# A change to a kernel

A Trainium2 kernel in raw Bass. Each change is traced through the code before it is run; then its result is given, and at the end why.

## The inputs

From the reference program:

~~~python
kernel_name = 'mk_flamingo_gated_d1_seqx_r4_4fb9d1'
~~~

The reference program's inputs, by name, type and shape:

~~~text
x: float32 [4, 1024, 256]
ctx_1024: float32 [4, 154, 256]
mask_BxS2_bk0: bool [4, 154]
g_xattn: float32 [1]
g_ffn: float32 [1]
L0_xattn_W_Q: float32 [256, 256]
L0_xattn_b_Q: float32 [256]
L0_xattn_W_K: float32 [256, 256]
L0_xattn_b_K: float32 [256]
L0_xattn_W_V: float32 [256, 256]
L0_xattn_b_V: float32 [256]
L0_xattn_W_O: float32 [256, 256]
L0_xattn_b_O: float32 [256]
L0_ffn_w_gate: int32 [768, 256]
L0_ffn_w_up: int32 [768, 256]
L0_ffn_w_down: int32 [256, 768]
~~~

## The kernel

This version passes the check below. Parts that the changes do not touch are left out, as marked.

~~~python
from contextlib import ExitStack
import concourse.bass as bass
from concourse import mybir
ALU = mybir.AluOpType
ACT = mybir.ActivationFunctionType
AX = mybir.AxisListType
F32 = mybir.dt.float32
F16 = mybir.dt.float16
I32 = mybir.dt.int32
U8 = mybir.dt.uint8
P = 128
EPS = 1e-5
WEIGHT_SCALE = 1.0 / 127.0
BATCH, SEQ, DIM = 4, 1024, 256
KEYS = 154
HEADS = 16
DH = DIM // HEADS
HIDDEN = 768
CHUNK = 512
TILES = CHUNK // P
CHUNKS = BATCH * SEQ // CHUNK
PER_BATCH = SEQ // CHUNK
DT = DIM // P
HT = HIDDEN // P
PAIRS = HEADS // 2
GROUPS = PAIRS // 2
PAIR_KEYS = 2 * KEYS
HALF_PAIRS = PAIRS // DT
ROWS = 103
TILE_ROWS = [ROWS, ROWS, PAIR_KEYS - 2 * ROWS]
SPLIT = KEYS - ROWS
ST_PER_GROUP = 2 * len(TILE_ROWS)
ST_PER_CHUNK = GROUPS * ST_PER_GROUP
PV_PARTS = [(0, 0), (1, 1), (1, 0), (2, 1)]
QK_SCALE = 16.0
MASK_ROW = 3 * 32
MAX_ROW = P - 2
MASK_ONE = 32768.0
MAX_UNIT = 4096.0
EXP_SCALE = 1.0 / (QK_SCALE * QK_SCALE * DH ** 0.5)
NARROW_MAX = 127.0
# ... lines 42 to 48 stand in the diff
    out_rows = out.rearrange("b (n p) d -> p (b n) d", p=P)
    with ExitStack() as ctx:
        def sb(name, shape, dtype=F32, stack=ctx):
            return stack.enter_context(nc.sbuf_tensor(name, shape, dtype))
        def sem(name, stack=ctx):
            return stack.enter_context(nc.semaphore(name))
        x_sb = sb("x_sb", [P, CHUNKS * TILES, DIM])
# ... lines 56 to 58 left out
        wi_d = sb("wi_d", [P, HT, DIM], I32)
        stats = sb("stats", [P, TILES, 6])
        mean_var = sb("mean_var", [P, TILES, 2])
        var_eps = sb("var_eps", [P, TILES])
        minus_half = sb("minus_half", [P, TILES])
        eps = sb("eps", [P, TILES])
        rstd = sb("rstd", [P, TILES])
# ... lines 66 to 71 left out
        with ExitStack() as att_stack:
            attention(nc, att_stack, sb, sem, x_rows, x_sb, ident, ffn_gate, wi_gu, wi_d, stats,
# ... lines 74 to 87 left out
def inverse_deviation(pool, n, stats_done, pool_step, var_eps, mean_var, eps, minus_half, rstd):
    pool.wait_ge(stats_done, n + 1)
    pool.tensor_tensor(var_eps[:], mean_var[:, :, 1], eps[:], ALU.add).then_inc(pool_step, 1)
    pool.wait_ge(pool_step, 2 * n + 1)
    pool.tensor_tensor(rstd[:], var_eps[:], minus_half[:], ALU.pow).then_inc(pool_step, 1)
def row_stats(dve, n, x_sb, stats, mean_var, stats_step, stats_done, normed, waiter):
    if not first(n):
        dve.wait_ge(normed, n)
    for t in range(TILES):
        last = dve.bn_stats(stats[:, t, :], x_sb[:, (TILES * n + t) % (TILES * CHUNKS), :])
    last.then_inc(stats_step, 1)
    dve.wait_ge(stats_step, n + 1)
    dve.tensor_copy(waiter[:], stats[:, 0, 0:1])
    for t in range(TILES):
        last = dve.bn_aggr(mean_var[:, t, :], stats[:, t, :])
    last.then_inc(stats_done, 1)
def normalise_rows(dve, n, x_sb, xh, mean_var, rstd, pool_step, xt_psum, normed):
    dve.wait_ge(pool_step, 2 * n + 2)
    if not first(n):
        dve.wait_ge(xt_psum, DT * n)
    for t in range(TILES):
        last = dve.tensor_scalar(xh[:, t, :], x_sb[:, TILES * n + t, :], mean_var[:, t, 0:1],
                                 rstd[:, t:t + 1], ALU.subtract, ALU.mult)
    last.then_inc(normed, 1)
def attention(nc, st, sb, sem, x_rows, x_sb, ident, ffn_gate, wi_gu, wi_d, stats, mean_var, var_eps,
              eps, minus_half, rstd, xh, xh_t, weights_loaded, w_gu16, w_d16, narrow_flag, ctx_t, mask, g_xattn, g_ffn,
              w_q, b_q, w_k, b_k, w_v, b_v, w_o, b_o, w_gate_t, w_up_t, w_down_t):
    def a_sb(name, shape, dtype=F32):
        return sb(name, shape, dtype, st)
    def a_sem(name):
        return sem(name, st)
    wq = a_sb("wq", [P, DT, DIM])
    wk = a_sb("wk", [P, DT, DIM])
    wv = a_sb("wv", [P, DT, DIM])
# ... lines 122 to 128 stand in the diff
    ctx2 = a_sb("ctx2", [P, DT, BATCH, 2, KEYS])
    mask_u8 = a_sb("mask_u8", [P, BATCH, KEYS], U8)
    mask_f = a_sb("mask_f", [P, BATCH, KEYS])
    some_valid = a_sb("some_valid", [P, BATCH])
    mask_row = a_sb("mask_row", [P, BATCH, KEYS], F16)
    mask_ones = a_sb("mask_ones", [P, CHUNK], F16)
    unit_row = a_sb("unit_row", [P, KEYS], F16)
    q_scratch = nc.dram_tensor("q_scratch", (2, 2, DIM, CHUNK), F16).ap()
    k_scratch = nc.dram_tensor("k_scratch", (2, DIM, BATCH * KEYS), F16).ap()
# ... lines 138 to 147 stand in the diff
    q_stack = a_sb("q_stack", [P, 2, PAIRS, CHUNK], F16)
    waiter = a_sb("waiter", [P, 1])
    neg_max = a_sb("neg_max", [P, TILES, HEADS])
    neg_max_t = a_sb("neg_max_t", [HEADS, CHUNK], F16)
# ... lines 152 to 155 left out
    probs = a_sb("probs", [P, 2 * ST_PER_GROUP, CHUNK])
    ou = a_sb("ou", [P, 2, CHUNK])
    rec = a_sb("rec", [P, 2, TILES, 4])
    att = a_sb("att", [P, TILES, DIM])
    att_t = a_sb("att_t", [P, DT, CHUNK])
    def bank(name):
        return st.enter_context(nc.psum_tensor(name, [P, 512], F32))
    work = [bank(f"work{i}") for i in range(2)]
    mx_bank = [bank(f"mx_bank{i}") for i in range(3)]
    st_bank = [bank(f"st_bank{i}") for i in range(2)]
    pv_bank = bank("pv_bank")
    k_params = a_sem("k_params")
    q_params = a_sem("q_params")
    v_params = a_sem("v_params")
# ... lines 170 to 183 stand in the diff
    k_psum = a_sem("k_psum")
    k_step = a_sem("k_step")
# ... lines 186 to 194 stand in the diff
    centred = a_sem("centred")
    normed = a_sem("normed")
    residual_ready = a_sem("residual_ready")
    xt_psum = a_sem("xt_psum")
    xt_sb = a_sem("xt_sb")
    q_psum = a_sem("q_psum")
    q_hi_done = a_sem("q_hi_done")
    q_lo_done = a_sem("q_lo_done")
    q_hi_bounced = [a_sem(f"q_hi_bounced{t}") for t in range(DT)]
    q_lo_bounced = [a_sem(f"q_lo_bounced{t}") for t in range(DT)]
    q_stacked = [a_sem(f"q_stacked{t}") for t in range(DT)]
    mx_psum = a_sem("mx_psum")
    mx_reduced = a_sem("mx_reduced")
# ... lines 208 to 223 left out
    at_sb = a_sem("at_sb")
    o_psum = a_sem("o_psum")
    x1_done = a_sem("x1_done")
# ... lines 227 to 232 stand in the diff
    def all_chunks(engine, chunk):
        with engine.Fori(0, BATCH - 1) as b:
            for j in range(PER_BATCH):
                chunk(b * PER_BATCH + j, b, j)
        for j in range(PER_BATCH):
            chunk((BATCH - 1) * PER_BATCH + j, BATCH - 1, j)
    def max_place(m):
        half, rest = divmod(m, TILES * HALF_PAIRS)
        t, p = divmod(rest, HALF_PAIRS)
        return t, half * HALF_PAIRS + p
    def peeled(b):
        return isinstance(b, int)
    with nc.Block() as block:
        @block.sync
# ... lines 247 to 279 stand in the diff
                    sp.dma_start(q_stack[MAX_ROW + r:MAX_ROW + r + 1, parity, :, :],
                                 neg_max_t[r:HEADS:2, :]).then_inc(max_stacked, 16)
            def next_v(c, b, g):
# ... lines 283 to 323 stand in the diff
            def chunk(c, b, j):
                moves_v = j == PER_BATCH - 1 and not peeled(b)
                if moves_v:
# ... lines 327 to 331 left out
                    next_v(c, b, GROUPS - 1)
                if not peeled(b):
                    stack_q(c + 2, j)
# ... lines 335 to 382 stand in the diff
            pool.tensor_copy(w_d16[:], wi_d[:]).then_inc(w_converted, 1)
            with pool.Fori(0, CHUNKS - 3) as c:
                prepare(c + 3)
            inverse_deviation(pool, CHUNKS, stats_done, pool_step, var_eps, mean_var, eps, minus_half, rstd)
            normalise_x(CHUNKS)
        @block.scalar
        def _(act):
            act.sem_inc(exp_done, CREDIT["exp_done"])
            act.sem_inc(pv_sb, CREDIT["pv_sb"])
# ... lines 392 to 395 left out
            def xt_copy(n, t):
                act.wait_ge(xt_psum, DT * n + t + 1)
                if not first(n):
                    act.wait_ge(q_psum, DT * n)
                act.copy(xh_t[:, t, :], mx_bank[1 + t][:, :]).then_inc(xt_sb, 1)
            def q_copy(n, t):
                act.wait_ge(q_psum, DT * n + t + 1)
                if not first(n):
                    act.wait_ge(q_hi_bounced[t], 16 * n)
                act.activation(q_hi[:, t, :], work[t][:, :], ACT.Identity, bias=bq[:, t:t + 1]).then_inc(q_hi_done, 1)
            def exp_tile(c, i):
                act.wait_ge(st_psum, ST_PER_CHUNK * c + i + 1)
                if i % ST_PER_GROUP == 0:
                    act.wait_ge(pv_psum, GROUPS * c + (i // ST_PER_GROUP - 1 + CREDIT["pv_psum"]))
                n = TILE_ROWS[i % 3]
                act.activation(probs[0:n, i % (2 * ST_PER_GROUP), :], st_bank[i % 2][0:n, :], ACT.Exp,
                               scale=EXP_SCALE).then_inc(exp_done, 1)
            def pv_copy(c, g):
                act.wait_ge(pv_psum, GROUPS * c + (g + 1 + CREDIT["pv_psum"]))
                act.wait_ge(nt_psum, GROUPS * c + (g - 1 + CREDIT["nt_psum"]))
                act.copy(ou[:, g % 2, :], pv_bank[:, :]).then_inc(pv_sb, 1)
            def at_copy(c, t):
                act.wait_ge(at_psum, DT * c + (t + 1 + CREDIT["at_psum"]))
                act.wait_ge(o_psum, 2 * c + CREDIT["o_psum"])
                act.copy(att_t[:, t, :], (work[1], mx_bank[2])[t][:, :]).then_inc(at_sb, 1)
            def prepare_q(n):
                for t in range(DT):
# ... lines 423 to 437 stand in the diff
                for g in range(1, GROUPS):
                    for i in range(ST_PER_GROUP):
                        exp_tile(c, ST_PER_GROUP * g + i)
# ... lines 441 to 443 left out
                if not peeled(b):
                    for t in range(DT):
                        xt_copy(c + 2, t)
# ... lines 447 to 464 left out
        def _(dve):
            dve.sem_inc(mx_reduced, CREDIT["mx_reduced"])
            dve.sem_inc(x1_done, CREDIT["x1_done"])
            def chunk_stats(n):
# ... lines 469 to 475 stand in the diff
            dve.tensor_reduce(some_valid[:], mask_f[:], AX.X, ALU.min).then_inc(mask_step, 1)
            dve.wait_ge(mask_step, 2)
            dve.tensor_scalar(some_valid[:], some_valid[:], -QK_SCALE, QK_SCALE, ALU.mult, ALU.add).then_inc(mask_step, 1)
            dve.wait_ge(mask_step, 3)
            for b in range(BATCH):
# ... lines 481 to 488 stand in the diff
                        last = dve.tensor_scalar(k_f[:, t, 2 * half + b, :],
                                                 st_bank[half][:, b * KEYS:b * KEYS + KEYS], bk[:, t:t + 1],
                                                 some_valid[:, 2 * half + b:2 * half + b + 1], ALU.add, ALU.mult)
                    last.then_inc(k_step, 1)
                dve.wait_ge(k_step, 3 * t + 2)
# ... lines 494 to 532 stand in the diff
                    dve.wait_ge(mxt_psum, n)
                dve.wait_ge(mx_psum, MX * n + m + 1)
                dve.tensor_reduce(neg_max[:, t, 2 * p:2 * p + 2],
                                  mx_bank[m % 3][:, 0:PAIR_KEYS].rearrange("q (r k) -> q r k", r=2),
                                  AX.X, ALU.max, negate=True).then_inc(mx_reduced, 1)
            def max_copy(n):
# ... lines 539 to 541 left out
                dve.tensor_scalar(neg_max_t[:, :], mx_bank[0][0:HEADS, :], 1.0 / MAX_UNIT, None,
                                  ALU.mult).then_inc(mxt_sb, 1)
            def normalise(c, g):
                src = nt_bank[g][:, :].rearrange("q (t h e d) -> q t h e d", t=TILES, h=4, e=2)
                dve.wait_ge(nt_psum, GROUPS * c + (g + 1 + CREDIT["nt_psum"]))
                dve.reciprocal(rec[:, g % 2], src[:, :, :, 1, 0]).then_inc(rec_done, 1)
                dve.wait_ge(rec_done, GROUPS * c + g + 1)
                dve.wait_ge(at_psum, DT * c + CREDIT["at_psum"])
                dst = att[:, :, 4 * DH * g:4 * DH * (g + 1)].rearrange("q t (h d) -> q t h d", h=4)
                dve.tensor_tensor(dst, src[:, :, :, 0, :], rec[:, g % 2].unsqueeze(3).broadcast_to([P, TILES, 4, DH]),
                                  ALU.mult).then_inc(att_done, 1)
            def residual(c, u):
                dve.wait_ge(o_psum, 2 * c + (u + 1 + CREDIT["o_psum"]))
                dve.wait_ge(residual_ready, c + 1)
# ... lines 556 to 571 stand in the diff
                if last_chunk:
                    dve.wait_ge(weights_loaded, 48)
                    dve.tensor_reduce(w_top[:, 0:1], wi_gu[:].rearrange("p t w n -> p (t w n)"), AX.X,
# ... lines 575 to 578 left out
                    dve.tensor_scalar(w_wide[:], w_top[:], NARROW_MAX, None, ALU.is_gt).then_inc(wide_found, 1)
# ... lines 580 to 587 left out
                    if g >= 2:
                        normalise(c, g - 2)
                if not last_chunk:
# ... lines 591 to 596 stand in the diff
                normalise(c, 3)
                for u in range(2):
# ... lines 599 to 601 left out
        def _(pe):
            pe.sem_inc(pv_psum, CREDIT["pv_psum"])
            pe.sem_inc(nt_psum, CREDIT["nt_psum"])
            pe.sem_inc(at_psum, CREDIT["at_psum"])
            pe.sem_inc(o_psum, CREDIT["o_psum"])
            def x_transposes(n, t):
                if t == 0:
                    pe.wait_ge(normed, n + 1)
                for i in range(TILES):
                    last = pe.transpose(mx_bank[1 + t][:, P * i:P * i + P], xh[:, i, P * t:P * t + P], ident[:])
                last.then_inc(xt_psum, 1)
            def q_project(n, t):
                pe.wait_ge(xt_sb, DT * n + DT)
                for k in range(DT):
                    last = pe.matmul(work[t][:, :], wq[:, k, P * t:P * t + P], xh_t[:, k, :],
                                     start=(k == 0), stop=(k == DT - 1))
                last.then_inc(q_psum, 1)
            def max_scores(n, b, parity, m):
                t, p = max_place(m)
                if m % (MX // DT) == 0:
                    pe.wait_ge(q_stacked[m // (MX // DT)], 16 * STACK_DMAS * (n + 1))
                    if m == 0 and not first(n):
                        pe.wait_ge(mxt_sb, n)
# ... lines 625 to 631 stand in the diff
                    last = pe.transpose(mx_bank[0][0:HEADS, P * i:P * i + P], neg_max[:, i, :], ident[:])
                last.then_inc(mxt_psum, 1)
            def scores(c, b, parity, i):
                if i == 0:
                    pe.wait_ge(max_stacked, 16 * 2 * (c + 1))
# ... lines 637 to 643 stand in the diff
                    pe.wait_ge(exp_done, ST_PER_CHUNK * c + (ST_PER_GROUP * (g + 1) + CREDIT["exp_done"]))
                    pe.wait_ge(v_ready[g], 16 * b + 16)
                    pe.wait_ge(pv_sb, GROUPS * c + (g + CREDIT["pv_sb"]))
                for p in range(2):
                    for part in (2 * second, 2 * second + 1):
                        tile, r = PV_PARTS[part]
                        at = 32 * (2 * p + r)
                        last = pe.matmul(
                            pv_bank[at:at + 32, :],
                            v_cur[:, 2 * g + p, part, :, :].rearrange("k e d -> k (e d)"),
                            probs[:, (ST_PER_GROUP * g + 3 * p + tile) % (2 * ST_PER_GROUP), :],
                            start=not second, stop=bool(second))
                if second:
                    last.then_inc(pv_psum, 1)
            def norm_transposes(c, g):
                pe.wait_ge(pv_sb, GROUPS * c + (g + 1 + CREDIT["pv_sb"]))
                for i in range(TILES):
                    last = pe.transpose(nt_bank[g][:, P * i:P * i + P], ou[:, g % 2, P * i:P * i + P], ident[:])
                last.then_inc(nt_psum, 1)
            def att_transposes(c, t):
                pe.wait_ge(att_done, GROUPS * c + 2 * t + 2)
                for i in range(TILES):
                    last = pe.transpose((work[1], mx_bank[2])[t][:, P * i:P * i + P], att[:, i, P * t:P * t + P], ident[:])
                last.then_inc(at_psum, 1)
            def out_project(c, u, k):
                if k:
                    pe.wait_ge(at_sb, DT * c + DT)
                for i in range(2):
                    q0 = P * (2 * u + i)
                    last = pe.matmul(work[u][:, DIM * i:DIM * i + DIM], att_t[:, k, q0:q0 + P], wo[:, k, :],
                                     start=(k == 0 and i == 0), stop=bool(k), skip_group_check=True)
                if k:
                    last.then_inc(o_psum, 1)
            def v_project(b):
# ... lines 678 to 691 stand in the diff
                    for k in range(DT):
# ... lines 693 to 723 stand in the diff
                for g in range(1, GROUPS):
                    if last_chunk and g == 2:
# ... lines 726 to 729 left out
                    m0, m1 = MX_STEPS[g - 1], MX_STEPS[g]
                    order = list(range(m0, m1))
                    def maxes(count):
                        for _ in range(count):
                            if order and not last_chunk:
                                max_scores(n, nb, nj, order.pop(0))
# ... lines 736 to 746 left out
                    if g >= 2:
                        pe.wait_ge(x1_done, 2 * c + (g - 3 + CREDIT["x1_done"]))
# ... lines 749 to 789 left out
def feed_forward(nc, st, sb, sem, out_rows, x_sb, ident, ffn_gate, wi_gu, wi_d, stats, mean_var,
# ... lines 791 to 801 left out
    def bank(name):
        return st.enter_context(nc.psum_tensor(name, [P, 512], F32))
# ... lines 804 to 809 left out
    stats_done = f_sem("f_stats_done")
    pool_step = f_sem("f_pool_step")
    normed = f_sem("f_normed")
    xt_psum = f_sem("f_xt_psum")
    xt_sb = f_sem("f_xt_sb")
# ... lines 815 to 863 left out
            def chunk_stats(n):
                row_stats(dve, n, x_sb, stats, mean_var, stats_step, stats_done, normed, waiter)
            def chunk_norm(n):
                normalise_rows(dve, n, x_sb, xh, mean_var, rstd, pool_step, xt_psum, normed)
# ... lines 868 to 932 left out
def feed_forward_narrow(nc, st, sb, sem, out_rows, x_sb, ident, ffn_gate, w_gu, w_d, stats, mean_var,
# ... lines 934 to 946 left out
    def bank(name):
        return st.enter_context(nc.psum_tensor("n_" + name, [P, 512], F32))
# ... lines 949 to 954 left out
    stats_done = f_sem("stats_done")
    pool_step = f_sem("pool_step")
# ... lines 957 to 976 left out
    with nc.Block() as block:
# ... lines 978 to 1023 left out
            def chunk_stats(n):
                row_stats(dve, n, x_sb, stats, mean_var, stats_step, stats_done, normed, waiter)
            def chunk_norm(n):
                normalise_rows(dve, n, x_sb, xh, mean_var, rstd, pool_step, xt_psum, normed)
# ... lines 1028 to 1069 left out
        def _(pe):
# ... lines 1071 to 1088 left out
            def down(c, parity, u):
                pe.wait_ge(h_lo_done, HT * c + HT)
                pe.wait_ge(y_done, 2 * c + (u - 1 + Y_CREDIT))
                for i in range(2):
                    q0 = P * (2 * u + i)
                    for h in range(HT):
                        for part in (h_hi, h_lo):
                            last = pe.matmul(down_bank[u][:, DIM * i:DIM * i + DIM], part[:, parity, h, q0:q0 + P],
                                             w_d[:, h, :], start=(h == 0 and part is h_hi),
                                             stop=(h == HT - 1 and part is h_lo))
                last.then_inc(down_psum, 1)
# ... lines 1100 to 1114 left out
def kernel(**inputs):
# ... lines 1116 to 1121 left out
    laid_out = {
        "x": a["x"],
        "ctx_t": ctx.reshape(-1, ctx.shape[-1]).T,
        "mask": a["mask_BxS2_bk0"],
        "g_xattn": a["g_xattn"],
# ... lines 1127 to 1133 stand in the diff
        "w_down_t": a["L0_ffn_w_down"].T,
    }
    nc = _bacc.Bacc("TRN2", target_bir_lowering=False, num_devices=1)
# ... lines 1137 to 1145 left out
~~~

## The check

Each version is built for the chip and then run in the instruction-level simulator with its race detector on. The run must end, and the outputs must be finite and agree with the reference within bounds. A version can fail by a data race, a semaphore race, a deadlock, NaN or inf, wrong values, a read of memory that it has not written, or a refusal by the build. The simulator fills memory that was never written with NaN and refuses most reads of bytes that still belong to an earlier tile. The race detector takes semaphore waits and drains, with what follows from them, as order. Queue order serves between TensorE's matmuls and transposes, except in the row-tile case below; on another engine it does not order a compute instruction's write after an earlier compute instruction's read, whatever the distance. It also counts as data races, when nothing orders them, two engines on one PSUM bank and 32-partition quadrant, reads included; two matmuls from different row tiles of one tiling mode into one bank and quadrant; and two Pool instructions in which different Q7 cores both read or both write the same 16 partitions, the cores being counted from each operand's start partition. A wait on an engine's compute instruction covers its earlier compute instructions. Most reads of SBUF or PSUM bytes last written under another tensor's name are refused, padding included.

## Change 1, to the kernel above

~~~diff
--- before.py
+++ after.py
@@ -42,7 +42,8 @@
 X_SCALE = 1024.0
 HIDDEN_SCALE = 0.25
 STACK_DMAS = 3
-K_STACK_DMAS = 3 * 2 + BATCH + 3
+K_STACK_DMAS = 3 * 2
+FIXED_ROW_DMAS = 3
 def flamingo_block(nc, x, ctx_t, mask, g_xattn, g_ffn, w_q, b_q, w_k, b_k, w_v, b_v, w_o, b_o,
                    w_gate_t, w_up_t, w_down_t, out):
     x_rows = x.rearrange("b (n p) d -> p (b n) d", p=P)
@@ -122,7 +123,8 @@
     wo = a_sb("wo", [P, DT, DIM])
     bq = a_sb("bq", [P, DT])
     bk = a_sb("bk", [P, DT])
-    bv = a_sb("bv", [P, DIM])
+    bv = a_sb("bv", [P, DT])
+    bv_wide = a_sb("bv_wide", [P, DT, P])
     bo = a_sb("bo", [P, DIM])
     gates = a_sb("gates", [P, 2])
     att_gate = a_sb("att_gate", [P, 1])
@@ -138,10 +140,9 @@
     k_f = a_sb("k_f", [P, DT, BATCH, KEYS])
     k_hi = a_sb("k_hi", [P, DT, BATCH, KEYS], F16)
     k_lo = a_sb("k_lo", [P, DT, BATCH, KEYS], F16)
-    k_stack = a_sb("k_stack", [P, BATCH, PAIRS, PAIR_KEYS], F16)
+    k_stack = a_sb("k_stack", [P, DT, BATCH, HALF_PAIRS, PAIR_KEYS], F16)
     v_all = a_sb("v_all", [P, BATCH, PAIRS, 4, 2, DH])
     v_cur = a_sb("v_cur", [P, PAIRS, 4, 2, DH])
-    v_mid = a_sb("v_mid", [P, DIM])
     head_rows = a_sb("head_rows", [P, 2])
     q_hi = a_sb("q_hi", [P, DT, CHUNK], F16)
     q_lo = a_sb("q_lo", [P, DT, CHUNK], F16)
@@ -170,14 +171,21 @@
     o_params = a_sem("o_params")
     mask_loaded = a_sem("mask_loaded")
     gate_params = a_sem("gate_params")
-    bv_loaded = a_sem("bv_loaded")
     x_first = a_sem("x_first")
     x_second = a_sem("x_second")
+    x_third = a_sem("x_third")
     x_rest = a_sem("x_rest")
     pool_init = a_sem("pool_init")
+    k_zeroed = a_sem("k_zeroed")
     zeroed = a_sem("zeroed")
+    fixed_values = a_sem("fixed_values")
+    fixed_rows = a_sem("fixed_rows")
+    mask_rows = a_sem("mask_rows")
+    v_fixed = a_sem("v_fixed")
     params_ready = a_sem("params_ready")
     wo_ready = a_sem("wo_ready")
+    bv_ready = a_sem("bv_ready")
+    bo_psum = a_sem("bo_psum")
     bo_ready = a_sem("bo_ready")
     gates_tanh = a_sem("gates_tanh")
     mask_step = a_sem("mask_step")
@@ -186,9 +194,8 @@
     k_split = a_sem("k_split")
     v_psum = a_sem("v_psum")
     v_step = a_sem("v_step")
-    v_done = a_sem("v_done")
-    k_bounced = a_sem("k_bounced")
-    k_stacked = a_sem("k_stacked")
+    k_bounced = [a_sem(f"k_bounced{t}") for t in range(DT)]
+    k_stacked = [a_sem(f"k_stacked{t}") for t in range(DT)]
     stats_done = a_sem("stats_done")
     stats_step = a_sem("stats_step")
     pool_step = a_sem("pool_step")
@@ -227,6 +234,7 @@
     nt_bank = [work[0], work[1], work[0], mx_bank[1]]
     v_banks = [st_bank[0], st_bank[1], pv_bank]
     MX = TILES * PAIRS
+    Q1_LOW_AT = (25, 29)
     MX_STEPS = [0, 10, 21, MX]
     CREDIT = {"mx_reduced": 3, "exp_done": 2, "pv_psum": 2, "pv_sb": 2, "nt_psum": 2, "at_psum": DT,
               "o_psum": 2, "x1_done": 2}
@@ -247,33 +255,32 @@
         def _(sp):
             rows = lambda w: w.rearrange("(t p) n -> p t n", p=P)
             keys_t = rows(ctx_t).rearrange("p t (b k) -> p t b k", b=BATCH)
+            wide = lambda v: v.rearrange("(a n) -> a n", a=1)
+            sp.dma_start(x_sb[:, 0:TILES, :], x_rows[:, 0:TILES, :]).then_inc(x_first, 16)
             sp.dma_start(wk[:], rows(w_k)).then_inc(k_params, 16)
             for t in range(DT):
                 sp.dma_start(ctx2[:, t, :, 0, :], keys_t[:, t]).then_inc(k_params, 16)
             sp.dma_start(bk[:], b_k).then_inc(k_params, 16)
-            sp.dma_start(x_sb[:, 0:TILES, :], x_rows[:, 0:TILES, :]).then_inc(x_first, 16)
             sp.dma_start(wq[:], rows(w_q)).then_inc(q_params, 16)
             sp.dma_start(bq[:], b_q).then_inc(q_params, 16)
-            for t in range(DT):
-                sp.dma_start(ctx2[:, t, :, 1, :], keys_t[:, t]).then_inc(v_params, 16)
-            sp.dma_start(wv[:], rows(w_v)).then_inc(v_params, 16)
+            sp.dma_start(x_sb[:, TILES:2 * TILES, :], x_rows[:, TILES:2 * TILES, :]).then_inc(x_second, 16)
+            def bounce_q(n, parity, i, t):
+                part, done, bounced = ((q_hi, q_hi_done, q_hi_bounced), (q_lo, q_lo_done, q_lo_bounced))[i]
+                sp.wait_ge(done, DT * n + t + 1)
+                sp.dma_start(q_scratch[parity, i, P * t:P * t + P, :], part[:, t, :]).then_inc(bounced[t], 16)
+            def stack_half(n, parity, t):
+                for block_row, i, bounced in ((0, 0, q_hi_bounced), (32, 0, q_hi_bounced), (64, 1, q_lo_bounced)):
+                    sp.wait_ge(bounced[t], 16 * n + 16)
+                    sp.dma_start(q_stack[block_row:block_row + 32, parity, HALF_PAIRS * t:HALF_PAIRS * (t + 1), :],
+                                 q_scratch[parity, i, P * t:P * t + P, :].rearrange("(a d) n -> d a n", d=32)
+                                 ).then_inc(q_stacked[t], 16)
             def stack_q(n, parity):
-                def bounce(i, t):
-                    part, done, bounced = ((q_hi, q_hi_done, q_hi_bounced), (q_lo, q_lo_done, q_lo_bounced))[i]
-                    sp.wait_ge(done, DT * n + t + 1)
-                    sp.dma_start(q_scratch[parity, i, P * t:P * t + P, :], part[:, t, :]).then_inc(bounced[t], 16)
-                def stack(t):
-                    for block_row, i, bounced in ((0, 0, q_hi_bounced), (32, 0, q_hi_bounced), (64, 1, q_lo_bounced)):
-                        sp.wait_ge(bounced[t], 16 * n + 16)
-                        sp.dma_start(q_stack[block_row:block_row + 32, parity, HALF_PAIRS * t:HALF_PAIRS * (t + 1), :],
-                                     q_scratch[parity, i, P * t:P * t + P, :].rearrange("(a d) n -> d a n", d=32)
-                                     ).then_inc(q_stacked[t], 16)
-                bounce(0, 0)
-                bounce(1, 0)
-                bounce(0, 1)
-                stack(0)
-                bounce(1, 1)
-                stack(1)
+                bounce_q(n, parity, 0, 0)
+                bounce_q(n, parity, 1, 0)
+                bounce_q(n, parity, 0, 1)
+                stack_half(n, parity, 0)
+                bounce_q(n, parity, 1, 1)
+                stack_half(n, parity, 1)
             def stack_max(n, parity):
                 sp.wait_ge(mxt_sb, n + 1)
                 for r in range(2):
@@ -283,41 +290,50 @@
                 sp.wait_ge(pv_psum, GROUPS * c + (g + 1 + CREDIT["pv_psum"]))
                 sp.dma_start(v_cur[0:ROWS, 2 * g:2 * g + 2, :, :, :],
                              v_all[0:ROWS, b + 1, 2 * g:2 * g + 2, :, :, :]).then_inc(v_ready[g], 16)
-            sp.wait_ge(k_split, DT)
-            for i, part in enumerate((k_hi, k_lo)):
-                sp.dma_start(k_scratch[i].rearrange("(t p) n -> p t n", p=P),
-                             part[:].rearrange("p t b k -> p t (b k)")).then_inc(k_bounced, 16)
-            sp.wait_ge(pool_init, 4)
-            sp.wait_ge(k_bounced, 32)
-            for block_row, i in ((0, 0), (32, 1), (64, 0)):
+            def bounce_k(t):
+                sp.wait_ge(k_split, t + 1)
+                for i, part in enumerate((k_hi, k_lo)):
+                    sp.dma_start(k_scratch[i, P * t:P * t + P, :],
+                                 part[:, t].rearrange("p b k -> p (b k)")).then_inc(k_bounced[t], 16)
+            def stack_k(t, block_row, i):
+                sp.wait_ge(k_bounced[t], 32)
+                sp.wait_ge(k_zeroed, 1)
                 for r in range(2):
                     row = block_row + DH * r
-                    sp.dma_start(k_stack[row:row + DH, :, :, r * KEYS:r * KEYS + KEYS],
-                                 k_scratch[i].rearrange("(a r d) (b k) -> r d b a k", r=2, d=DH, k=KEYS)[r]
-                                 ).then_inc(k_stacked, 16)
-            sp.wait_ge(mask_step, 4)
-            for b in range(BATCH):
-                sp.dma_start(k_stack[MASK_ROW:MASK_ROW + 1, b, :, :].rearrange("q a (r k) -> q (a r) k", r=2),
-                             mask_row[0:1, b, :].unsqueeze(1).broadcast_to([1, HEADS, KEYS])).then_inc(k_stacked, 16)
-            sp.wait_ge(pool_init, 8)
-            sp.wait_ge(zeroed, 1)
-            for r in range(2):
-                sp.dma_start(k_stack[MAX_ROW + r:MAX_ROW + r + 1, :, :, r * KEYS:r * KEYS + KEYS]
-                             .rearrange("q b a k -> q (b a) k"),
-                             unit_row[0:1, :].unsqueeze(1).broadcast_to([1, BATCH * PAIRS, KEYS])).then_inc(k_stacked, 16)
-            sp.dma_start(q_stack[MASK_ROW:MASK_ROW + 1, :, :, :].rearrange("q s a n -> q (s a) n"),
-                         mask_ones[0:1, :].unsqueeze(1).broadcast_to([1, 2 * PAIRS, CHUNK])).then_inc(k_stacked, 16)
-            stack_q(0, 0)
-            sp.dma_start(x_sb[:, TILES:2 * TILES, :], x_rows[:, TILES:2 * TILES, :]).then_inc(x_second, 16)
+                    for_pairs = k_scratch[i, P * t:P * t + P, :].rearrange("(a r d) (b k) -> r d b a k", r=2, d=DH, k=KEYS)
+                    sp.dma_start(k_stack[row:row + DH, t, :, :, r * KEYS:r * KEYS + KEYS],
+                                 for_pairs[r]).then_inc(k_stacked[t], 16)
+            bounce_k(0)
+            for t in range(DT):
+                sp.dma_start(ctx2[:, t, :, 1, :], keys_t[:, t]).then_inc(v_params, 16)
+            sp.dma_start(wv[:], rows(w_v)).then_inc(v_params, 16)
+            stack_k(0, 0, 0)
+            stack_k(0, 64, 0)
+            bounce_q(0, 0, 0, 0)
+            bounce_q(0, 0, 1, 0)
+            stack_k(0, 32, 1)
+            bounce_k(1)
+            stack_half(0, 0, 0)
+            bounce_q(0, 0, 0, 1)
+            bounce_q(0, 0, 1, 1)
+            for block_row, i in ((0, 0), (32, 1), (64, 0)):
+                stack_k(1, block_row, i)
+            stack_half(0, 0, 1)
             sp.dma_start(wo[:], rows(w_o)).then_inc(o_params, 16)
-            sp.wait_ge(v_step, 2 + 4)
-            sp.wait_ge(v_done, 2)
+            sp.dma_start(bv[:], b_v).then_inc(o_params, 16)
+            for g, gate in enumerate((g_xattn, g_ffn)):
+                sp.dma_start(gates[:, g:g + 1], wide(gate).broadcast_to([P, 1])).then_inc(gate_params, 16)
+            sp.dma_start(bo[:], wide(b_o).broadcast_to([P, DIM])).then_inc(gate_params, 16)
+            sp.dma_start(x_sb[:, 2 * TILES:3 * TILES, :], x_rows[:, 2 * TILES:3 * TILES, :]).then_inc(x_third, 16)
+            sp.wait_ge(v_step, 4)
+            sp.wait_ge(v_fixed, 4)
+            sp.wait_ge(zeroed, 2)
             for g in range(GROUPS):
                 sp.dma_start(v_cur[0:ROWS, 2 * g:2 * g + 2, :, :, :],
                              v_all[0:ROWS, 0, 2 * g:2 * g + 2, :, :, :]).then_inc(v_ready[g], 16)
             stack_q(1, 1)
             stack_max(0, 0)
-            sp.dma_start(x_sb[:, 2 * TILES:, :], x_rows[:, 2 * TILES:, :]).then_inc(x_rest, 16)
+            sp.dma_start(x_sb[:, 3 * TILES:, :], x_rows[:, 3 * TILES:, :]).then_inc(x_rest, 16)
             sp.dma_start(wi_gu[:, :, 0, :], rows(w_gate_t)).then_inc(weights_loaded, 16)
             sp.dma_start(wi_gu[:, :, 1, :], rows(w_up_t)).then_inc(weights_loaded, 16)
             sp.dma_start(wi_d[:], rows(w_down_t)).then_inc(weights_loaded, 16)
@@ -335,48 +351,74 @@
             all_chunks(sp, chunk)
         @block.gpsimd
         def _(pool):
-            wide = lambda v: v.rearrange("(a n) -> a n", a=1)
             pool.dma_start(mask_u8[:], mask.unsqueeze(0).broadcast_to([P, BATCH, KEYS])).then_inc(mask_loaded, 16)
-            pool.dma_start(gates[:, 0:1], wide(g_xattn).broadcast_to([P, 1])).then_inc(gate_params, 16)
-            pool.dma_start(gates[:, 1:2], wide(g_ffn).broadcast_to([P, 1])).then_inc(gate_params, 16)
-            pool.dma_start(bv[:], wide(b_v).broadcast_to([P, DIM])).then_inc(bv_loaded, 16)
-            pool.dma_start(bo[:], wide(b_o).broadcast_to([P, DIM])).then_inc(gate_params, 16)
             pool.memset(ident[:], 0.0).then_inc(pool_init, 1)
             pool.memset(minus_half[:], -0.5).then_inc(pool_init, 1)
             pool.memset(eps[:], EPS).then_inc(pool_init, 1)
-            pool.memset(k_stack[:].rearrange("p b a k -> p (b a k)").bitcast(mybir.dt.uint32), 0).then_inc(pool_init, 1)
-            pool.wait_ge(pool_init, 4)
+            pool.wait_ge(pool_init, 3)
             pool.affine_select(out=ident[:], in_=ident[:], compare_op=ALU.not_equal, fill=1.0, base=0,
                                pattern=[[-1, P]], channel_multiplier=1).then_inc(pool_init, 1)
+            pool.memset(k_stack[:].rearrange("p t b a k -> p (t b a k)").bitcast(mybir.dt.uint32), 0).then_inc(k_zeroed, 1)
+            inverse_deviation(pool, 0, stats_done, pool_step, var_eps, mean_var, eps, minus_half, rstd)
+            pool.memset(q_stack[96:P, :, :, :].rearrange("p s a n -> p (s a n)").bitcast(mybir.dt.uint32), 0).then_inc(zeroed, 1)
+            pool.memset(unit_row[:], MAX_UNIT).then_inc(fixed_values, 1)
+            pool.memset(mask_ones[:], MASK_ONE).then_inc(fixed_values, 1)
+            pool.wait_ge(fixed_values, 2)
+            pool.wait_ge(k_zeroed, 1)
+            for r in range(2):
+                pool.dma_start(k_stack[MAX_ROW + r:MAX_ROW + r + 1, :, :, :, r * KEYS:r * KEYS + KEYS]
+                               .rearrange("q t b a k -> q (t b a) k"),
+                               unit_row[0:1, :].unsqueeze(1).broadcast_to([1, BATCH * PAIRS, KEYS])).then_inc(fixed_rows, 16)
+            pool.wait_ge(zeroed, 1)
+            pool.dma_start(q_stack[MASK_ROW:MASK_ROW + 1, :, :, :].rearrange("q s a n -> q (s a) n"),
+                           mask_ones[0:1, :].unsqueeze(1).broadcast_to([1, 2 * PAIRS, CHUNK])).then_inc(fixed_rows, 16)
             pool.memset(head_rows[:], 1.0).then_inc(pool_init, 1)
             pool.memset(ones_col[:], 1.0)
-            pool.memset(unit_row[:], MAX_UNIT).then_inc(pool_init, 1)
-            pool.memset(mask_ones[:], MASK_ONE).then_inc(pool_init, 1)
-            pool.wait_ge(pool_init, 6)
+            pool.wait_ge(pool_init, 5)
             pool.affine_select(out=head_rows[:, 0:1], in_=head_rows[:, 0:1], compare_op=ALU.is_gt, fill=0.0,
                                base=SPLIT, pattern=[[0, 1]], channel_multiplier=-1).then_inc(pool_init, 1)
             pool.affine_select(out=head_rows[:, 1:2], in_=head_rows[:, 1:2], compare_op=ALU.is_ge, fill=0.0,
                                base=-SPLIT, pattern=[[0, 1]], channel_multiplier=1).then_inc(pool_init, 1)
+            for b in range(BATCH):
+                last = pool.memset(v_all[96:P, b, :, 3, 0, :], 0.0)
+            last.then_inc(v_fixed, 1)
             def normalise_x(n):
-                pool.wait_ge(x_rest, 16)
+                pool.wait_ge({1: x_second, 2: x_third}.get(n, x_rest) if isinstance(n, int) else x_rest, 16)
                 pool.wait_ge(pool_step, 2 * n + 2)
                 pool.wait_ge(xt_psum, DT * n)
                 rows_n = x_sb[:, bass.ds(TILES * (0 if isinstance(n, int) and n == CHUNKS else n), TILES), :]
                 pool.tensor_tensor(xh[:], rows_n,
                                    mean_var[:, :, 0:1].broadcast_to([P, TILES, DIM]), ALU.subtract).then_inc(centred, 1)
-                pool.wait_ge(centred, n - 1)
+                pool.wait_ge(centred, n)
                 pool.tensor_tensor(xh[:], xh[:], rstd[:].unsqueeze(2).broadcast_to([P, TILES, DIM]),
                                    ALU.mult).then_inc(normed, 1)
-            def prepare(n):
-                inverse_deviation(pool, n, stats_done, pool_step, var_eps, mean_var, eps, minus_half, rstd)
-                if not (isinstance(n, int) and n < 2):
-                    normalise_x(n)
+            def add_bias(n):
                 pool.wait_ge(bo_ready, 1)
                 pool.wait_ge(normed, n + 1)
                 rows_n = x_sb[:, bass.ds(TILES * n, TILES), :]
                 pool.tensor_tensor(rows_n, rows_n, bo[:].unsqueeze(1).broadcast_to([P, TILES, DIM]), ALU.add).then_inc(residual_ready, 1)
-            prepare(0)
-            prepare(1)
+            def prepare(n):
+                inverse_deviation(pool, n, stats_done, pool_step, var_eps, mean_var, eps, minus_half, rstd)
+                normalise_x(n)
+                add_bias(n)
+            inverse_deviation(pool, 1, stats_done, pool_step, var_eps, mean_var, eps, minus_half, rstd)
+            normalise_x(1)
+            for b in range(BATCH):
+                last = pool.memset(v_all[:, b, :, :, 1, :], 1.0)
+            last.then_inc(v_fixed, 1)
+            pool.wait_ge(v_fixed, 2)
+            for part, (tile, r) in enumerate(PV_PARTS):
+                if tile == 1:
+                    for b in range(BATCH):
+                        ones = v_all[:, b, :, part, 1, :]
+                        last = pool.affine_select(out=ones, in_=ones, compare_op=ALU.is_ge if r else ALU.is_gt, fill=0.0,
+                                                  base=-SPLIT if r else SPLIT, pattern=[[0, PAIRS], [0, DH]],
+                                                  channel_multiplier=1 if r else -1)
+                    last.then_inc(v_fixed, 1)
+            pool.memset(v_cur[96:P, :, :, :, :], 0.0).then_inc(zeroed, 1)
+            pool.memset(probs[96:P, :, :].rearrange("p s n -> p (s n)"), 0.0).then_inc(zeroed, 1)
+            add_bias(0)
+            add_bias(1)
             prepare(2)
             pool.wait_ge(weights_loaded, 48)
             pool.tensor_copy(w_gu16[:], wi_gu[:]).then_inc(w_converted, 1)
@@ -423,15 +465,43 @@
                     xt_copy(n, t)
                 for t in range(DT):
                     q_copy(n, t)
+            def v_copies(b):
+                for part, (tile, r) in enumerate(PV_PARTS):
+                    m = TILE_ROWS[tile]
+                    act.wait_ge(v_psum, 3 * b + tile + 1)
+                    heads = v_banks[tile][0:m, 0:DIM].rearrange("p (a r d) -> p a r d", r=2, d=DH)[:, :, r, :]
+                    act.activation(v_all[0:m, b, :, part, 0, :], heads, ACT.Copy,
+                                   scale=head_rows[0:m, r:r + 1] if tile == 1 else 1.0).then_inc(v_step, 1)
+            def mask_rows_of(t):
+                act.wait_ge(mask_step, 4)
+                act.wait_ge(k_zeroed, 1)
+                for b in range(BATCH):
+                    last = act.copy(k_stack[MASK_ROW:MASK_ROW + 1, t, b, :, :].rearrange("q a (r k) -> q (a r) k", r=2),
+                                    mask_row[MASK_ROW:MASK_ROW + 1, b, :].unsqueeze(1).broadcast_to([1, HEADS // DT, KEYS]))
+                last.then_inc(mask_rows, 1)
+            mask_rows_of(0)
             prepare_q(0)
+            mask_rows_of(1)
+            act.wait_ge(pool_init, 7)
+            act.wait_ge(v_fixed, 1)
+            v_copies(0)
+            v_copies(1)
+            for t in range(DT):
+                xt_copy(1, t)
+            v_copies(2)
+            for t in range(DT):
+                q_copy(1, t)
+            v_copies(3)
             act.wait_ge(gate_params, 48)
-            act.wait_ge(o_params, 16)
+            act.wait_ge(o_params, 32)
             act.activation(att_gate[:], gates[:, 0:1], ACT.Tanh).then_inc(gates_tanh, 1)
             act.activation(ffn_gate[:], gates[:, 1:2], ACT.Tanh).then_inc(gates_tanh, 1)
+            for t in range(DT):
+                last = act.copy(bv_wide[:, t, :], bv[:, t:t + 1].broadcast_to([P, P]))
+            last.then_inc(bv_ready, 1)
             act.wait_ge(gates_tanh, 2)
             act.activation(wo[:], wo[:], ACT.Copy, scale=att_gate[:, 0:1]).then_inc(wo_ready, 1)
-            act.activation(bo[:], bo[:], ACT.Copy, scale=att_gate[:, 0:1]).then_inc(bo_ready, 1)
-            prepare_q(1)
+            act.wait_ge(zeroed, 3)
             for i in range(ST_PER_GROUP):
                 exp_tile(0, i)
             def chunk(c, b, j):
@@ -469,7 +539,8 @@
                 row_stats(dve, n, x_sb, stats, mean_var, stats_step, stats_done, normed, waiter)
             def chunk_norm(n):
                 normalise_rows(dve, n, x_sb, xh, mean_var, rstd, pool_step, xt_psum, normed)
-            dve.memset(q_stack[96:P, :, :, :].rearrange("p s a n -> p (s a n)").bitcast(mybir.dt.uint32), 0).then_inc(zeroed, 1)
+            dve.wait_ge(x_first, 16)
+            chunk_stats(0)
             dve.wait_ge(mask_loaded, 16)
             dve.tensor_copy(mask_f[:], mask_u8[:]).then_inc(mask_step, 1)
             dve.wait_ge(mask_step, 1)
@@ -481,8 +552,9 @@
                 last = dve.tensor_scalar(mask_row[:, b, :], mask_f[:, b, :], some_valid[:, b:b + 1],
                                          -MASK_ONE / QK_SCALE, ALU.mult, ALU.mult)
             last.then_inc(mask_step, 1)
-            dve.wait_ge(k_params, 64)
-            for t in range(DT):
+            chunk_norm(0)
+            def split_k(t):
+                dve.wait_ge(k_params, 64)
                 for half in range(2):
                     dve.wait_ge(k_psum, 2 * t + half + 1)
                     for b in range(2):
@@ -494,39 +566,17 @@
                 dve.tensor_copy(k_hi[:, t], k_f[:, t]).then_inc(k_step, 1)
                 dve.wait_ge(k_step, 3 * t + 3)
                 dve.tensor_tensor(k_lo[:, t], k_f[:, t], k_hi[:, t], ALU.subtract).then_inc(k_split, 1)
-            dve.wait_ge(x_first, 16)
-            chunk_stats(0)
-            chunk_norm(0)
             def q_low(n, t):
                 dve.wait_ge(q_hi_done, DT * n + t + 1)
                 if not first(n):
                     dve.wait_ge(q_lo_bounced[t], 16 * n)
                 dve.scalar_tensor_tensor(q_lo[:, t, :], work[t][:, :], bq[:, t:t + 1], q_hi[:, t, :],
                                          ALU.add, ALU.subtract).then_inc(q_lo_done, 1)
-            dve.memset(v_all[:, :, :, :, 1, :], 1.0)
-            dve.memset(v_all[96:P, :, :, 3, 0, :], 0.0).then_inc(v_step, 1)
-            dve.memset(v_cur[96:P, :, :, :, :], 0.0).then_inc(zeroed, 1)
             for t in range(DT):
+                split_k(t)
                 q_low(0, t)
-            dve.memset(probs[96:P, :, :].rearrange("p s n -> p (s n)"), 0.0).then_inc(zeroed, 1)
             dve.wait_ge(x_second, 16)
             chunk_stats(1)
-            dve.wait_ge(v_step, 1)
-            dve.wait_ge(pool_init, 10)
-            dve.wait_ge(bv_loaded, 16)
-            bv_heads = bv[:].rearrange("p (a r d) -> p a r d", r=2, d=DH)
-            def v_of_batch(b):
-                for part, (tile, r) in enumerate(PV_PARTS):
-                    m = TILE_ROWS[tile]
-                    dve.wait_ge(v_psum, 3 * b + tile + 1)
-                    src = v_banks[tile]
-                    heads = src[0:m, 0:DIM].rearrange("p (a r d) -> p a r d", r=2, d=DH)[:, :, r, :]
-                    dve.tensor_tensor(v_all[0:m, b, :, part, 0, :], heads, bv_heads[0:m, :, r, :],
-                                      ALU.add).then_inc(v_step, 1)
-                    if tile == 1:
-                        dve.wait_ge(v_step, 4 * b + part + 2)
-                        both = v_all[0:m, b, :, part, :, :]
-                        dve.tensor_scalar(both, both, head_rows[0:m, r:r + 1], None, ALU.mult).then_inc(v_done, 1)
             def max_tile(n, m):
                 t, p = max_place(m)
                 if m == 0 and not first(n):
@@ -556,16 +606,16 @@
                 rows = x_sb[:, bass.ds(TILES * c + 2 * u, 2), :]
                 dve.tensor_tensor(rows, rows, work[u][:, :].rearrange("q (t d) -> q t d", t=2),
                                   ALU.add).then_inc(x1_done, 1)
-            v_of_batch(0)
-            chunk_norm(1)
-            for b in range(1, BATCH):
-                v_of_batch(b)
-            for t in range(DT):
-                q_low(1, t)
             for m in range(MX):
                 max_tile(0, m)
+                if m in Q1_LOW_AT:
+                    q_low(1, Q1_LOW_AT.index(m))
             max_copy(0)
-            dve.wait_ge(x_rest, 16)
+            dve.wait_ge(bo_psum, 1)
+            dve.wait_ge(gates_tanh, 2)
+            dve.scalar_tensor_tensor(bo[:], bo[:], att_gate[:, 0:1], pv_bank[:, 0:DIM], ALU.mult,
+                                     ALU.add).then_inc(bo_ready, 1)
+            dve.wait_ge(x_third, 16)
             chunk_stats(2)
             def chunk(c, b, j):
                 last_chunk = peeled(b) and j == PER_BATCH - 1
@@ -591,6 +641,7 @@
                     max_copy(c + 1)
                 normalise(c, 2)
                 if not peeled(b):
+                    dve.wait_ge(x_rest, 16)
                     chunk_stats(c + 3)
                     for t in range(DT):
                         q_low(c + 2, t)
@@ -625,7 +676,7 @@
                 before = m - 3 if m >= 3 else (MX - 2, MX - 1, MX - 3)[m] - MX
                 pe.wait_ge(mx_reduced, MX * n + (before + 1 + CREDIT["mx_reduced"]))
                 pe.matmul(mx_bank[m % 3][:, 0:PAIR_KEYS], q_stack[0:MAX_ROW, parity, p, P * t:P * t + P],
-                          k_stack[0:MAX_ROW, b, p, :], start=True, stop=True).then_inc(mx_psum, 1)
+                          k_stack[0:MAX_ROW, p // HALF_PAIRS, b, p % HALF_PAIRS, :], start=True, stop=True).then_inc(mx_psum, 1)
             def max_transposes(n):
                 pe.wait_ge(mx_reduced, MX * n + (MX + CREDIT["mx_reduced"]))
                 for i in range(TILES):
@@ -637,7 +688,7 @@
                 tile, p = i % 3, i // 3
                 m = TILE_ROWS[tile]
                 pe.wait_ge(exp_done, ST_PER_CHUNK * c + (i - 1 + CREDIT["exp_done"]))
-                pe.matmul(st_bank[i % 2][0:m, :], k_stack[:, b, p, ROWS * tile:ROWS * tile + m],
+                pe.matmul(st_bank[i % 2][0:m, :], k_stack[:, p // HALF_PAIRS, b, p % HALF_PAIRS, ROWS * tile:ROWS * tile + m],
                           q_stack[:, parity, p, :], start=True, stop=True).then_inc(st_psum, 1)
             def values(c, b, g, second):
                 if not second:
@@ -678,14 +729,13 @@
                 for tile in range(3):
                     m = TILE_ROWS[tile]
                     if b:
-                        pe.wait_ge(v_step, 1 + 4 * (b - 1) + (1, 3, 4)[tile])
+                        pe.wait_ge(v_step, 4 * (b - 1) + (1, 3, 4)[tile])
                     keys = ctx2[:, :, b, :, :].rearrange("p t r k -> p t (r k)")
                     for k in range(DT):
                         last = pe.matmul(v_banks[tile][0:m, 0:DIM], keys[:, k, ROWS * tile:ROWS * tile + m], wv[:, k, :],
                                          start=(k == 0), stop=(k == DT - 1))
                     last.then_inc(v_psum, 1)
-            pe.wait_ge(k_params, 64)
-            for t in range(DT):
+            def k_project(t):
                 for half in range(2):
                     if t:
                         pe.wait_ge(k_step, half + 1)
@@ -693,31 +743,52 @@
                         last = pe.matmul(st_bank[half][:, 0:PAIR_KEYS], wk[:, k, P * t:P * t + P],
                                          ctx2[:, k, 2 * half:2 * half + 2, 0, :], start=(k == 0), stop=(k == DT - 1))
                     last.then_inc(k_psum, 1)
-            pe.wait_ge(pool_init, 5)
+            def first_maxes(m0, m1):
+                for m in range(m0, m1):
+                    if m % (MX // DT) == 0:
+                        pe.wait_ge(k_stacked[m // (MX // DT)], 16 * K_STACK_DMAS)
+                        pe.wait_ge(mask_rows, m // (MX // DT) + 1)
+                    max_scores(0, 0, 0, m)
+            pe.wait_ge(k_params, 64)
+            k_project(0)
+            pe.wait_ge(pool_init, 4)
             for t in range(DT):
                 x_transposes(0, t)
             pe.wait_ge(params_ready, 2)
-            for t in range(DT):
-                q_project(0, t)
+            q_project(0, 0)
+            k_project(1)
+            q_project(0, 1)
             pe.wait_ge(v_params, 48)
+            pe.wait_ge(k_step, 5)
             v_project(0)
+            v_project(1)
+            pe.wait_ge(fixed_rows, 16 * FIXED_ROW_DMAS)
+            first_maxes(0, 9)
+            pe.wait_ge(mx_reduced, 9 + CREDIT["mx_reduced"])
             for t in range(DT):
                 x_transposes(1, t)
-            for b in range(1, BATCH):
-                v_project(b)
+            v_project(2)
+            pe.wait_ge(xt_sb, 2 * DT)
             pe.wait_ge(q_lo_done, DT)
-            for t in range(DT):
-                q_project(1, t)
-            pe.wait_ge(k_stacked, 16 * K_STACK_DMAS)
-            pe.wait_ge(zeroed, 3)
-            pe.wait_ge(v_step, 1 + 4 * BATCH)
-            for m in range(MX):
-                max_scores(0, 0, 0, m)
+            first_maxes(9, 16)
+            q_project(1, 0)
+            first_maxes(16, 22)
+            q_project(1, 1)
+            first_maxes(22, 27)
+            v_project(3)
+            first_maxes(27, MX)
+            pe.wait_ge(v_step, 4 * BATCH)
+            pe.wait_ge(bv_ready, 1)
+            pe.wait_ge(wo_ready, 1)
+            for k in range(DT):
+                last = pe.matmul(pv_bank[:, 0:DIM], bv_wide[:, k, :], wo[:, k, :], start=(k == 0), stop=(k == DT - 1))
+            last.then_inc(bo_psum, 1)
             max_transposes(0)
             for i in range(ST_PER_GROUP):
                 scores(0, 0, 0, i)
             pe.wait_ge(mxt_sb, 1)
-            pe.wait_ge(wo_ready, 1)
+            pe.wait_ge(bo_ready, 1)
+            pe.wait_ge(zeroed, 3)
             def chunk(c, b, j):
                 n, nb, nj = c + 1, (b if j == 0 else b + 1), 1 - j
                 last_chunk = peeled(b) and j == PER_BATCH - 1
@@ -1127,7 +1198,7 @@
         "g_ffn": a["g_ffn"],
         "w_q": a["L0_xattn_W_Q"], "b_q": a["L0_xattn_b_Q"].reshape(DT, P).T,
         "w_k": a["L0_xattn_W_K"], "b_k": a["L0_xattn_b_K"].reshape(DT, P).T,
-        "w_v": a["L0_xattn_W_V"], "b_v": a["L0_xattn_b_V"],
+        "w_v": a["L0_xattn_W_V"], "b_v": a["L0_xattn_b_V"].reshape(DT, P).T,
         "w_o": a["L0_xattn_W_O"], "b_o": a["L0_xattn_b_O"],
         "w_gate_t": a["L0_ffn_w_gate"].T,
         "w_up_t": a["L0_ffn_w_up"].T,
~~~

### Trace

1. Hunks in order.
- Constants: `K_STACK_DMAS` = 6 per half, `FIXED_ROW_DMAS` = 3.
- `bv` becomes [P, DT], `bv_wide` is new, `k_stack` gains a `t` axis, `v_mid` goes.
- Semaphores: new `x_third`, `k_zeroed`, `fixed_values`, `fixed_rows`, `mask_rows`, `v_fixed`, `bv_ready`, `bo_psum`; `k_bounced` and `k_stacked` per half; `bv_loaded` and `v_done` go. `Q1_LOW_AT`.
- Sync: loads reordered, K and Q bounced and stacked per half, `bv`, gates and `bo` loaded here, `x_third`.
- Pool: memsets of `k_stack`, `q_stack`, `v_all`, `v_cur`, `probs`; fixed-row DMAs; selects on the ones of `v_all`; `normalise_x(1)` moves here; `centred` wait is now `n`.
- Scalar: `v_copies`, `mask_rows_of`, `bv_wide`.
- Vector: stats first, `split_k`, `q_low(1)` among the maxes, `bo` folded from `pv_bank`.
- Tensor: new prologue order, bias matmul into `pv_bank`.
- Host: `b_v` reshaped to [P, DT].

2. Counts. `pool_init`: three memsets give 3, the ident select 4 (PE waits 4), `head_rows` 5, two selects 7 (ACT waits 7). `centred`: the first call is n=1, so `wait_ge(centred, n)` matches. `normed`: DVE gives 1, Pool's `normalise_x(1)` follows `xt_psum` ≥ 2, itself after `normed` ≥ 1. `v_step`: four per batch, 16 in all, matching `4 * BATCH`. `k_stacked[t]`: three `stack_k` × 2 = 6 DMAs = 96. `o_params` 32, `gate_params` 48, `fixed_rows` 48, each waited at its full value. All agree.

3. `zeroed` and `v_fixed` come from Pool alone. `zeroed`: `q_stack` 1, `v_cur` 2, `probs` 3. `v_fixed`: memset 1, ones 2, selects 3 and 4. Waits at partial values (1, 2) follow Pool program order, as the old `wait_ge(pool_init, 6)` did with later increments pending. No foreign increment fills a count.

4. Is there a cycle? DVE: `split_k(0)`, `q_low(0,0)`, `split_k(1)`, `q_low(0,1)`, `chunk_stats(1)`, maxes. PE: `k_project(0)`, transposes, `q_project(0,0)`, `k_project(1)` (`k_step` 1, 2), `q_project(0,1)`, `k_step` 5 from `split_k(1)`. ACT's `mask_rows_of(0)` needs `mask_step` 4 and `k_zeroed`, both early. Sync's `stack_half(0,0,1)` needs `q_lo_done` 2, available. `x_transposes(1)` needs `normed` 2: Pool needs `stats_done` 2, given before DVE's maxes. `q_low(1,0)` after m=25 needs `q_copy(1,0)`, behind `v_copies(2)` (PE `v_project(2)`) and `q_project(1,0)`, issued before max 16. `v_project(3)` needs `v_step` 9, 11, 12 from `v_copies(2)`. `bo_psum` precedes `max_transposes(0)`, and DVE waits for it after `max_copy(0)`. Pool's `add_bias(0)` waits for `bo_ready`, after all its memsets. `stack_q(1,1)` sits behind `v_fixed` 4 and `zeroed` 2, which precede `add_bias`. The chain is acyclic.

5. PSUM `st_bank` and `pv_bank`. `v_project(0)` overwrites the K results after `k_step` 5, the increment of the last read of half 1 at t=1; it covers half 0. `v_project(b)` tile 1 waits `4(b-1)+3`, after parts 1 and 2. The bias matmul follows `v_step` 16. `values` reuses `pv_bank` after `pe.wait_ge(bo_ready, 1)`. Closed.

6. PSUM `mx_bank`. Max m=1 writes `mx_bank[1]`, read by `xt_copy(0)`; `q_project(0,0)` waited `xt_sb` 2. `x_transposes(1)` follows `mx_reduced` 12, nine reductions plus credit 3. `first_maxes(9,16)` follows `xt_sb` 4. Ordered each time.

7. PSUM `work`. `q_project(1,t)` follows `q_lo_done` ≥ 2. `q_low(1,t)` waits `q_hi_done`, so ACT and DVE reads are serial. `xt_copy(1)` waits `q_psum` 2 before it rewrites `xh_t`.

8. `k_stack` writers. DMAs cover rows 0–95 after `k_zeroed`; ACT writes row 96 after `k_zeroed`, reading partition 96 of `mask_row`, which is written on all partitions; Pool DMAs write rows 126–127 after `k_zeroed`. Disjoint. PE waits `fixed_rows`, `k_stacked`, `mask_rows`. `stack_max(0,0)` into `q_stack` rows 126–127 follows `zeroed` 2. The head mapping: row 128t+32a+16r+d gives pair 4t+a, as `p // HALF_PAIRS`, `p % HALF_PAIRS` read it.

9. `v_all` bytes. Pool zeroes rows 96–127 of part 3, e=0; ACT writes rows 0–101 there after `v_fixed` 1. Row 102 stays zero. The ones (e=1) are disjoint from ACT's e=0. Row 102 of part 3 has weight from `probs` slot tile 2, row 102, zeroed by the memset; ACT waits `zeroed` 3 before `exp_tile`. Selects keep rows < 51 for r=0 and ≥ 51 for r=1, matching `head_rows`. `next_v` reads batches 1–3 after `pv_psum`, behind PE's `v_step` 16.

10. Values. Softmax rows sum to one, so the V bias enters as `b_v·wo`. `bv_wide[k, m]` = `b_v[128t+k]`, `wo` is already gated (`wo_ready`), and DVE forms `bo*gate + psum`. This equals gate·(b_o + b_v W_o). `bo` reaches DVE through `gates_tanh`, behind `gate_params` 48.

11. Do Pool neighbours break the Q7 rule? The check counts cores from each operand's start partition. A memset starting at 96 maps partitions 96–111 to core 0; a memset over all 128 partitions maps them to core 6. The pair: `pool.memset(v_all[96:P, b, :, 3, 0, :], 0.0)` with `v_fixed` 1, then `pool.memset(v_all[:, b, :, :, 1, :], 1.0)`. Pool's own wait `wait_ge(v_fixed, 2)` comes only after the second. Between them stand waits on `stats_done` 2, `pool_step` 3 and 4, `centred` 1. `pool_step` 3 is incremented by a later Pool compute instruction, and a wait on an engine's compute instruction covers its earlier compute instructions, so the zero memset is ordered before the ones.

12. Other such neighbours. `memset(q_stack[96:P])` follows the `pool_step` 2 instruction, which writes `rstd` on all partitions, with no wait; `memset(unit_row[:])` follows it directly. After the selects on `v_all[:]`, `memset(v_cur[96:P])` and `memset(probs[96:P])` come with no wait on `v_fixed` 4. Here core 6 and core 0 both write partitions 96–111, unordered. The tensors differ, yet the rule as worded names the same 16 partitions, not the same bytes. In the passing code every printed Pool operand starts at partition 0; the memsets at 96 ran on DVE. The Trainium skill, GPSIMD Engine Reference, states that consecutive Pool instructions are no barrier between cores and that each core starts the next instruction once its own share is done. The first instance is certain in program order: `pool.tensor_tensor(rstd[:], ...)` then `pool.memset(q_stack[96:P, ...])`, then `memset(unit_row[:])` writing 96–127 from cores 6 and 7 while cores 0 and 1 are counted on the `q_stack` memset. No wait lies between; `wait_ge(zeroed, 1)` comes only after the unit-row DMAs.

13. Late x loads. `chunk_stats(2)` waits `x_third`, `chunk_stats(c+3)` waits `x_rest`; `add_bias(n)` follows `normed` n+1. Space shrinks by `v_mid` and is otherwise even.

14. Weighing. Counts, cycles, PSUM reuse and values close. The open item is step 12: Pool memsets starting at partition 96 beside full-partition Pool writes with no wait, which the stated rule counts as a race if it goes by partitions rather than by bytes. That reading is uncertain, since the tensors differ, but no line closes it and it is met on every schedule, early in the prologue. The forecast is a data race on Pool.

Verdict before the run: it fails with a data race (chance of passing: 40 in 100).

### Result

The version failed with a data race.

~~~text
RaceCondition: Serialization hazard (Pool instruction with Q7 core 6 writing SBUF partitions 96-111 then Pool instruction with Q7 core 0 writing SBUF partitions 96-111): the earlier instruction is Pool instruction #13 and engine Pool is only synchronized with Pool instructions through #12 when the current instruction issues; two Q7 cores both reading, or both writing, the same 16 SBUF partitions at the same time can corrupt data and hang the Pool engine (seen on trn2 hardware). Make the Pool engine wait for the earlier instruction's completion before it issues the current one.
Earlier instruction:
I-295 :  PL TensorTensor wait:S[pool_step]>=1 out=[dt.float32@rstd_set:[[4, 128], [1, 4]]] in=[dt.float32@var_eps_set:[[4, 128], [1, 4]], dt.float32@minus_half_set:[[4, 128], [1, 4]]] op=AluOpType.pow  update:S[pool_step]++1
Current instruction:
I-296 :  PL Memset out=[dt.uint32@q_stack_set+393216:[[4096, 32], [1, 4096]]] mode=Const constant=0  update:S[zeroed]++1
~~~

## Trying a fix

Step 12 found it: #13 (I-295) writes `rstd` with core 6 on partitions 96-111; I-296 clears `q_stack` with core 0, synchronized through #12. Waits are needed entering and leaving every 96-start run; step 11 overlooks `var_eps` behind the `v_all` zeroes, and `add_bias(0)` follows `probs`.

~~~diff
--- before.py
+++ after.py
@@ -361,8 +361,8 @@
             pool.memset(k_stack[:].rearrange("p t b a k -> p (t b a k)").bitcast(mybir.dt.uint32), 0).then_inc(k_zeroed, 1)
             inverse_deviation(pool, 0, stats_done, pool_step, var_eps, mean_var, eps, minus_half, rstd)
-            pool.memset(q_stack[96:P, :, :, :].rearrange("p s a n -> p (s a n)").bitcast(mybir.dt.uint32), 0).then_inc(zeroed, 1)
             pool.memset(unit_row[:], MAX_UNIT).then_inc(fixed_values, 1)
             pool.memset(mask_ones[:], MASK_ONE).then_inc(fixed_values, 1)
             pool.wait_ge(fixed_values, 2)
+            pool.memset(q_stack[96:P, :, :, :].rearrange("p s a n -> p (s a n)").bitcast(mybir.dt.uint32), 0).then_inc(zeroed, 1)
             pool.wait_ge(k_zeroed, 1)
             for r in range(2):
@@ -380,7 +380,9 @@
             pool.affine_select(out=head_rows[:, 1:2], in_=head_rows[:, 1:2], compare_op=ALU.is_ge, fill=0.0,
                                base=-SPLIT, pattern=[[0, 1]], channel_multiplier=1).then_inc(pool_init, 1)
+            pool.wait_ge(pool_init, 7)
             for b in range(BATCH):
                 last = pool.memset(v_all[96:P, b, :, 3, 0, :], 0.0)
             last.then_inc(v_fixed, 1)
+            pool.wait_ge(v_fixed, 1)
             def normalise_x(n):
                 pool.wait_ge({1: x_second, 2: x_third}.get(n, x_rest) if isinstance(n, int) else x_rest, 16)
@@ -416,6 +418,8 @@
                                                   channel_multiplier=1 if r else -1)
                     last.then_inc(v_fixed, 1)
+            pool.wait_ge(v_fixed, 4)
             pool.memset(v_cur[96:P, :, :, :, :], 0.0).then_inc(zeroed, 1)
             pool.memset(probs[96:P, :, :].rearrange("p s n -> p (s n)"), 0.0).then_inc(zeroed, 1)
+            pool.wait_ge(zeroed, 3)
             add_bias(0)
             add_bias(1)
~~~

`fixed_values` 2 now covers `rstd` and both fills before `q_stack` is cleared, and the existing `zeroed` 1 wait precedes `head_rows`. `pool_init` 7, `v_fixed` 1 and 4, and `zeroed` 3 close the other switches. Every added wait counts only earlier Pool increments, so no total changes and no cycle arises. A second fault elsewhere in the long new prologue, hidden until now, is the remaining risk; passing is more likely than not. Chance of passing: 75 in 100.

The patched version passed the check.

The run confirms that, with every printed switch between a start at 96 and a start at 0 fenced, the check passes; the patched version was not run on a chip. The moved `q_stack` memset and the four new waits cure the fault with completion waits. No run took the hunks singly, so none is proven alone. Given up is the overlap of Pool's Q7 cores at those switches; no part of the change is undone.

## Why change 1 failed

The rule that decides the case comes from the check and the message: cores are counted from each operand's start partition, and different cores may not both read or both write the same 16 partitions unordered, whatever the tensor. Before the change the memsets starting at 96 ran on DVE, and every printed Pool operand started at partition 0.

The message reports corruption and hangs on trn2; this kernel was not run on a chip.

The trace in hindsight. Step 11 falls short in what it left out: it closed a distant pair but missed the nearer neighbours of the `v_all[96:P]` memsets, fenced in the patched version by `pool_init` 7 and `v_fixed` 1. The "otherwise even" of step 13 is off by 8 bytes a partition, since `bv` and `bv_wide` together hold 258 values where the old `bv` held 256.

Step 12 decided it, and the result settles the doubt of step 14: the rule goes by partitions, not bytes. Of the further pairs of step 12, the patched version puts the `unit_row` memset ahead of the `q_stack` memset behind `fixed_values` 2, and fences `v_cur` and `probs` from the selects by `v_fixed` 4. `add_bias(0)` after the `probs` memset went unexamined in the trace; `zeroed` 3 now stands between. Step 4 passed over `params_ready`, whose increments are left out.

To carry over. When operands of Pool compute instructions start at different partitions, check each such instruction against the Pool instructions before and after it, in any tensor. Where different cores would both read or both write the same 16 partitions, the later instruction must be ordered after the earlier one's completion. A wait on the earlier instruction's completion semaphore gives that order, as does a wait on that of a Pool compute instruction between the two, or a wait from which either completion follows.
